# Graph attention over a dense adjacency with a checked fast path

A Trainium2 kernel in raw Bass, and a series of changes to it. Each change is traced through the code, then its result is given.

The kernel normalises x, projects it with the weights, and computes attention whose leaky-ReLU exponentials factor into row and column terms. Setup leaves `whe`, `aw`, `row` and `q_col` in SBUF; then 4 supertiles of 8 adjacency chunks stream through a four-slot ring. The scalar engine turns each chunk into fp8 sign codes, the tensor engine transposes them into banks 0 to 3, the vector engine multiplies the mask with `unmasked`, and the tensor engine accumulates in banks 4 to 7. GpSimd tallies whether all adjacency entries are 0 or 1 and forms the output rows of the first three supertiles; a flag selects a general path if some entry is not or a range test fails. Counting semaphores such as `coded`, `transposed`, `masked` and `mm_done` order the engines.

## The inputs

The reference program's inputs, by name, type and shape:

~~~text
x: float32 [4096, 128]
adj: float32 [4096, 4096]
L0_gnn_W: float32 [128, 128]
L0_gnn_a: float32 [256]
L1_gnn_W: float32 [128, 128]
L1_gnn_B: float32 [128]
~~~

## The kernel

This version passes the check below.

~~~python
import concourse.bass as bass
from concourse import mybir
from contextlib import ExitStack
REDUCE_MAX = bass.bass_isa.ReduceOp.max
N, D, P = 4096, 128, 128
NB = N // P
HR = 512
NH = N // HR
NS = NH // 2
KB = HR // P
CW = 1024
CPS = 2 * N // CW
AR = 4
GW = 4
GPC = CW // (GW * P)
GPS = N // (GW * P)
UPS = 2 * GPS
CR = 4
E1 = D + 1
E2 = D + 2
XO = 8
BPO = NB // XO
AQ = 4
BPQ = NB // AQ
MOMENTS_AHEAD = 3
TB = 4
WR = 2
MR = 2
POOL_STEPS = 12
G0_STEPS = 18
G1_STEPS = 6
RECIPROCAL_MAX = 1.0e18
TINY = 1.0e-30
EPS = 1e-5
SLOPE = 0.2
RANGE = 20.0
MASKED = -3.0e38
BELOW_ONE = 1.0 - 2.0 ** -24
def gnn_program(nc, x, adj, w0, a0, w1, b1, out):
    fp32, fp8, i32 = mybir.dt.float32, mybir.dt.float8e4, mybir.dt.int32
    ALU, ACT, AX = mybir.AluOpType, mybir.ActivationFunctionType, mybir.AxisListType
    adj_chunks = adj.rearrange("(s p k) (c n) -> s c p k n", k=KB, p=P, n=CW)
    adj_tiles = adj.rearrange("(s p k) n -> s k p n", p=P, k=KB)
    x_octants = x.rearrange("(o p k) d -> o p k d", p=P, k=KB)
    out_halves = out.rearrange("(s p k) d -> s p k d", k=KB, p=P)
    out_tiles = out.rearrange("(s p k) d -> s k p d", k=KB, p=P)
    adj_diagonal = [bass.AP(adj.tensor, adj.offset + k * (N + 1), [[KB * (N + 1), P], [HR * (N + 1), NH]])
                    for k in range(KB)]
    ctx = ExitStack()
    with ctx:
        def sb(name, shape, dt=fp32):
            return ctx.enter_context(nc.sbuf_tensor(name, shape, dt))
        def sem(name):
            return ctx.enter_context(nc.semaphore(name))
        ring = sb("adj_ring", [P, AR, KB * CW])
        x_sb = sb("x_sb", [P, NB, D])
        hT = sb("hT", [P, N])
        whe = sb("whe", [P, NB, E2])
        aw = sb("aw", [P, NB, E1])
        row = sb("row", [P, N])
        unmasked = sb("unmasked", [P, MR, GW, 2 * HR])
        weights = [hT[:, n * GW * HR:(n + 1) * GW * HR] for n in range(WR)]
        codes = sb("codes", [P, CR, KB * CW], fp8)
        summed = sb("summed", [P, 2, KB, E1])
        rden = sb("rden", [P, 2, KB])
        ident = sb("ident", [P, P])
        offdiag = sb("offdiag", [P, P])
        w0_sb = sb("w0_sb", [P, E2])
        w0T = sb("w0T", [P, D])
        a_sb = sb("a_sb", [P, 2])
        ones = sb("ones", [P, P])
        stats = sb("stats", [P, NB, 6])
        mv = sb("mv", [P, NB, 2])
        std = sb("std", [P, NB])
        rstd = sb("rstd", [P, NB])
        eps_t = sb("eps_t", [P, 1])
        below_one = sb("below_one", [P, 1])
        minus_one = sb("minus_one", [P, 1])
        q_col = sb("q_col", [P, NB])
        diag = sb("diag", [P, NB])
        sd_sum = sb("sd_sum", [P, NB])
        pair_ii = sb("pair_ii", [P, NB])
        w_self = sb("w_self", [P, NB])
        w_diag = sb("w_diag", [P, NB])
        ends = sb("ends", [P, 4])
        ends_all = sb("ends_all", [P, 4])
        neg_dmax = sb("neg_dmax", [P, 1])
        signs = sb("signs", [P, CPS])
        sizes = sb("sizes", [P, CPS])
        entries = sb("entries", [P, CPS // 2])
        excess = sb("excess", [P, 2, CPS // 2])
        excess_sum = sb("excess_sum", [P, CPS // 2])
        plain = sb("plain", [P, CPS // 2])
        plain_all = sb("plain_all", [P, 1])
        end_max = sb("end_max", [P, 1])
        good = sb("good", [P, 1])
        bad = sb("bad", [P, 1])
        bad_all = sb("bad_all", [P, 1])
        flag = sb("flag", [P, 1], i32)
        w1_sb = sb("w1_sb", [P, D])
        b1_sb = sb("b1_sb", [P, D])
        s_tile = sb("s_tile", [P, 1])
        top = sb("top", [P, 1])
        top_s = sb("top_s", [P, 1])
        top_l = sb("top_l", [P, 1])
        neg_top = sb("neg_top", [P, 1])
        den = sb("den", [P, 1])
        x1_tile = sb("x1_tile", [P, D])
        h2 = sb("h2", [P, D])
        h2T = sb("h2T", [P, D])
        code_words = codes[:, :, :].bitcast(fp32).rearrange("p c (k n) -> p c k n", k=KB)
        g_adj, g_score, g_weight, g_wT = (ring[:, n, :] for n in range(4))
        g_diag_d = unmasked[:, 0, 0, 0:KB * P]
        msg = aw[:, :, 0:D]
        def hn_block(b):
            return unmasked[:, b // 16, b % 16 // 4, b % 4 * P:(b % 4 + 1) * P]
        bank = [ctx.enter_context(nc.psum_tensor(f"bank{n}", [P, 512], fp32)) for n in range(8)]
        tr_bank = [bank[n][:, :].bitcast(fp8).rearrange("p (i e) -> p e i", e=GW) for n in range(TB)]
        def acc_of(h, k):
            return bank[4 + 2 * h + k // 2][:, (k % 2) * E1:(k % 2 + 1) * E1]
        w_loaded, a_loaded, diag_loaded = sem("w_loaded"), sem("a_loaded"), sem("diag_loaded")
        x_loaded = [sem(f"x_loaded{o}") for o in range(XO)]
        adj_ready = [sem(f"adj_ready{c}") for c in range(AR)]
        consts_set, ident_set = sem("consts_set"), sem("ident_set")
        w0T_done, w0T_copied, wa_done, wa_copied = (
            sem(n) for n in ("w0T_done", "w0T_copied", "wa_done", "wa_copied"))
        stats_set, moments_set, std_set, rstd_set, hn_done, hT_done, hT_copied = (
            sem(n) for n in ("stats_set", "moments_set", "std_set", "rstd_set", "hn_done", "hT_done", "hT_copied"))
        whe_done, whe_copied, s_spread, s_row_low, s_row_high, row_set = (
            sem(n) for n in ("whe_done", "whe_copied", "s_spread", "s_row_low", "s_row_high", "row_set"))
        ends_step, ends_reduced, dmax_set, a_set, q_set, aw_set, sd_set, pair_done, self_step = (
            sem(n) for n in ("ends_step", "ends_reduced", "dmax_set", "a_set", "q_set", "aw_set", "sd_set",
                             "pair_done", "self_step"))
        end_max_set = sem("end_max_set")
        transposed, unmasked_set, masked, mm_done, coded, summed_up = (
            sem(n) for n in ("transposed", "unmasked_set", "masked", "mm_done", "coded", "summed_up"))
        summed_set, rden_set, pool_step, finished, rows_free = (
            sem(n) for n in ("summed_set", "rden_set", "pool_step", "finished", "rows_free"))
        verdict_step, bad_reduced, flag_set = sem("verdict_step"), sem("bad_reduced"), sem("flag_set")
        g_w1, g_b1, g_loaded, g_diag, g_drow, g_drow_set = (
            sem(n) for n in ("g_w1", "g_b1", "g_loaded", "g_diag", "g_drow", "g_drow_set"))
        g0_vec, g0_exp, g0_tr, g0_ev, g0_mm, g0_std, g0_h2tr, g0_h2T, g0_msg = (
            sem(n) for n in ("g0_vec", "g0_exp", "g0_tr", "g0_ev", "g0_mm", "g0_std", "g0_h2tr",
                             "g0_h2T", "g0_msg"))
        g1_loaded, g1_vec, g1_act, g1_tr, g1_ev, g1_mm, g1_row_free = (
            sem(n) for n in ("g1_loaded", "g1_vec", "g1_act", "g1_tr", "g1_ev", "g1_mm", "g1_row_free"))
        block = ctx.enter_context(nc.Block())
        @block.sync
        def _(sp):
            sp.dma_start(w0_sb[:, 0:D], w0).then_inc(w_loaded, 16)
            with nc.allow_non_contiguous_dma(reason="256 values"):
                sp.dma_start(a_sb[:, :], a0.rearrange("(c d) -> d c", c=2)).then_inc(a_loaded, 16)
            def load_chunk(s, idx):
                half = s * 2 + idx % 2
                sp.dma_start(ring[:, idx % AR, :].rearrange("p (k n) -> p k n", k=KB),
                             adj_chunks[half, idx // 2]).then_inc(adj_ready[idx % AR], 16)
            def load_into_used_slot(s, idx):
                sp.wait_ge(summed_up, s * CPS + idx - AR + 1)
                load_chunk(s, idx)
            sp.nop().then_inc(rows_free, 2 * 16)
            def store(s, h):
                half = s * 2 + h
                sp.wait_ge(finished, half + 1)
                sp.dma_start(out_halves[half], summed[:, h, :, 0:D]).then_inc(rows_free, 16)
            for o in range(XO):
                sp.dma_start(x_sb[:, o * BPO:(o + 1) * BPO, :], x_octants[o]).then_inc(x_loaded[o], 16)
            load_chunk(0, 0)
            with nc.allow_non_contiguous_dma(reason="4096 values"):
                for k in range(KB):
                    sp.dma_start(diag[:, :].rearrange("p (s k) -> p k s", k=KB)[:, k, :],
                                 adj_diagonal[k]).then_inc(diag_loaded, 16)
            for idx in range(1, AR):
                load_chunk(0, idx)
            for idx in range(AR, CPS):
                load_into_used_slot(0, idx)
            with sp.Fori(1, NS) as s:
                for idx in range(CPS):
                    load_into_used_slot(s, idx)
                for h in range(2):
                    store(s - 1, h)
            for h in range(2):
                store(NS - 1, h)
            sp.wait_ge(rows_free, 16 * (NH + 2))
            sp.wait_ge(flag_set, 1)
            general = sp.value_load(flag[0:1, 0:1])
            with sp.If(general != 0):
                sp.dma_start(w1_sb[:, :], w1).then_inc(g_w1, 16)
                sp.dma_start(b1_sb[:, :], b1.partition_broadcast(P)).then_inc(g_b1, 16)
                def load_row_tile(sup, k):
                    if not (isinstance(sup, int) and sup + k == 0):
                        sp.wait_ge(g0_vec, G0_STEPS * (sup * KB + k - 1) + 1)
                    sp.dma_start(g_adj, adj_tiles[sup, k]).then_inc(g_loaded, 16)
                def store_and_load(sup, k, before):
                    sp.wait_ge(g1_vec, G1_STEPS * (sup * KB + k))
                    sp.dma_start(out_tiles[before], summed[:, 0, 0, 0:D]).then_inc(g1_row_free, 16)
                    sp.dma_start(g_adj, adj_tiles[sup, k]).then_inc(g1_loaded, 16)
                for k in range(KB):
                    load_row_tile(0, k)
                with sp.Fori(1, NH) as sup:
                    for k in range(KB):
                        load_row_tile(sup, k)
                sp.nop().then_inc(g1_row_free, 16)
                sp.wait_ge(g0_vec, G0_STEPS * (NB - 1) + 1)
                sp.dma_start(g_adj, adj_tiles[0, 0]).then_inc(g1_loaded, 16)
                for k in range(1, KB):
                    store_and_load(0, k, (0, k - 1))
                with sp.Fori(1, NH) as sup:
                    store_and_load(sup, 0, (sup - 1, KB - 1))
                    for k in range(1, KB):
                        store_and_load(sup, k, (sup, k - 1))
                sp.wait_ge(g1_vec, G1_STEPS * NB)
                sp.dma_start(out_tiles[NH - 1, KB - 1], summed[:, 0, 0, 0:D]).then_inc(g1_row_free, 16)
                sp.wait_ge(g1_row_free, 16 * (NB + 1))
        @block.gpsimd
        def _(pool):
            nc.gpsimd.memset(ident[:, :], 0.0).then_inc(consts_set, 1)
            nc.gpsimd.memset(offdiag[:, :], 1.0).then_inc(consts_set, 1)
            nc.gpsimd.memset(ones[:, :], 1.0).then_inc(consts_set, 1)
            nc.gpsimd.memset(eps_t[:, :], EPS).then_inc(consts_set, 1)
            nc.gpsimd.memset(below_one[:, :], BELOW_ONE).then_inc(consts_set, 1)
            nc.gpsimd.memset(minus_one[:, :], -1.0).then_inc(consts_set, 1)
            nc.gpsimd.memset(entries[:, :], float(KB * CW)).then_inc(consts_set, 1)
            nc.gpsimd.memset(excess_sum[:, :], 0.0).then_inc(consts_set, 1)
            pool.wait_ge(consts_set, 8)
            for tile, fill in ((ident, 1.0), (offdiag, 0.0)):
                nc.gpsimd.affine_select(out=tile[:, :], in_=tile[:, :], compare_op=ALU.not_equal, fill=fill,
                                        base=0, pattern=[[-1, P]], channel_multiplier=1).then_inc(ident_set, 1)
            pool.wait_ge(ends_step, 4)
            nc.gpsimd.partition_all_reduce(ends_all[:, :], ends[:, :], P,
                                           REDUCE_MAX).then_inc(ends_reduced, 1)
            pool.wait_ge(a_set, 1)
            for q in range(AQ):
                quarter = slice(q * BPQ, (q + 1) * BPQ)
                nc.gpsimd.tensor_tensor(aw[:, quarter, 0:D], whe[:, quarter, 0:D],
                                        aw[:, quarter, D:D + 1].broadcast_to([P, BPQ, D]), ALU.mult).then_inc(aw_set, 1)
            def tally(s, part):
                done = part * (CPS // 2)
                chunks = slice(done, done + CPS // 2)
                pool.wait_ge(summed_up, s * CPS + done + CPS // 2)
                nc.gpsimd.tensor_tensor(excess[:, part, :], sizes[:, chunks], sizes[:, chunks],
                                        ALU.add).then_inc(pool_step, 1)
                pool.wait_ge(pool_step, s * POOL_STEPS + 4 * part + 1)
                pool.wait_ge(coded, s * CPS + done + CPS // 2)
                nc.gpsimd.tensor_tensor(excess[:, part, :], excess[:, part, :], signs[:, chunks],
                                        ALU.add).then_inc(pool_step, 1)
                pool.wait_ge(pool_step, s * POOL_STEPS + 4 * part + 2)
                nc.gpsimd.tensor_tensor(excess[:, part, :], excess[:, part, :], entries[:, :],
                                        ALU.subtract).then_inc(pool_step, 1)
                pool.wait_ge(pool_step, s * POOL_STEPS + 4 * part + 3)
                nc.gpsimd.tensor_tensor(excess[:, part, :], excess[:, part, :], excess[:, part, :],
                                        ALU.mult).then_inc(pool_step, 1)
            def add_up(part):
                nc.gpsimd.tensor_tensor(excess_sum[:, :], excess_sum[:, :], excess[:, part, :],
                                        ALU.add).then_inc(pool_step, 1)
            def output_rows(s, h):
                pool.wait_ge(rden_set, s * 2 + h + 1)
                nc.gpsimd.tensor_tensor(summed[:, h, :, 0:D], summed[:, h, :, 0:D],
                                        rden[:, h, :].rearrange("p (k o) -> p k o", o=1).broadcast_to([P, KB, D]),
                                        ALU.mult).then_inc(pool_step, 1)
                pool.wait_ge(pool_step, s * POOL_STEPS + 9 + 2 * h)
                add_up(h)
                nc.gpsimd.tensor_tensor(summed[:, h, :, 0:D], summed[:, h, :, 0:D],
                                        x_sb[:, bass.ds((s * 2 + h) * KB, KB), :], ALU.add).then_inc(finished, 1)
            with pool.Fori(0, NS - 1) as s:
                tally(s, 0)
                tally(s, 1)
                output_rows(s, 0)
                output_rows(s, 1)
            tally(NS - 1, 0)
            tally(NS - 1, 1)
            for part in range(2):
                pool.wait_ge(pool_step, (NS - 1) * POOL_STEPS + 8 + part)
                add_up(part)
            pool.wait_ge(verdict_step, 4)
            nc.gpsimd.partition_all_reduce(bad_all[:, :], bad[:, :], P,
                                           REDUCE_MAX).then_inc(bad_reduced, 1)
        @block.tensor
        def _(pe):
            pe.wait_ge(ident_set, 2)
            pe.wait_ge(w_loaded, 16)
            nc.tensor.transpose(bank[7][:, 0:D], w0_sb[:, 0:D], ident[:, :]).then_inc(w0T_done, 1)
            pe.wait_ge(w0T_copied, 1)
            pe.wait_ge(a_loaded, 16)
            nc.tensor.matmul(bank[6][:, 0:2], w0T[:, :], a_sb[:, :], start=True, stop=True).then_inc(wa_done, 1)
            def transpose_h(n):
                pe.wait_ge(hn_done, n + 1)
                if n >= 2:
                    pe.wait_ge(hT_copied, n - 1)
                for b in range(4):
                    last = nc.tensor.transpose(bank[n % 2][:, b * P:(b + 1) * P],
                                               hn_block(4 * n + b), ident[:, :])
                last.then_inc(hT_done, 1)
            def project(n):
                pe.wait_ge(hT_copied, n + 1)
                for half in range(2):
                    if n >= 1:
                        pe.wait_ge(whe_copied, 2 * n - 1 + half)
                    for b in range(2):
                        nb = 4 * n + 2 * half + b
                        last = nc.tensor.matmul(bank[2 + half][:, b * E2:(b + 1) * E2], hT[:, nb * P:(nb + 1) * P],
                                                w0_sb[:, :], start=(b == 0), stop=(b == 1), skip_group_check=True)
                    last.then_inc(whe_done, 1)
            def spread_s(n):
                pe.wait_ge(whe_copied, 2 * n + 2)
                if n >= 4:
                    pe.wait_ge(s_row_low, n - 3)
                for b in range(4):
                    last = nc.tensor.transpose(bank[4 + n % 4][:, b * P:(b + 1) * P],
                                               whe[:, 4 * n + b, D:D + 1].broadcast_to([P, P]), ident[:, :])
                last.then_inc(s_spread, 1)
            transpose_h(0)
            pe.wait_ge(wa_copied, 1)
            for n in range(NB // 4):
                if n + 1 < NB // 4:
                    transpose_h(n + 1)
                if n >= 1 and n + 1 < NB // 4:
                    spread_s(n - 1)
                project(n)
            spread_s(NB // 4 - 2)
            spread_s(NB // 4 - 1)
            pe.wait_ge(hT_copied, NB // 4)
            pe.wait_ge(whe_copied, NB // 2)
            pe.wait_ge(s_row_high, 4)
            def transpose_unit(s, u, first):
                idx, part = u // 4 * 2 + u % 2, u // 2 % 2
                if part == 0:
                    pe.wait_ge(coded, s * CPS + idx + 1)
                if not first or u >= TB:
                    pe.wait_ge(masked, s * UPS + u - TB + 1)
                for k in range(KB):
                    last = nc.tensor.transpose(bank[u % TB][:, k * P:(k + 1) * P],
                                               code_words[:, idx % CR, k, part * P:(part + 1) * P], ident[:, :])
                last.then_inc(transposed, 1)
            def multiply_unit(s, u, first, blocks=range(GW)):
                g, h = u // 2, u % 2
                if g == 0 and not first:
                    pe.wait_ge(summed_set, s * 2 - 1 + h)
                pe.wait_ge(masked, s * UPS + u + 1)
                for e in blocks:
                    jb = GW * g + e
                    if first and h == 0 and jb % BPQ == 0:
                        pe.wait_ge(aw_set, jb // BPQ + 1)
                    for k in range(KB):
                        last = nc.tensor.matmul(acc_of(h, k),
                                                weights[u % WR][:, e * HR + k * P:e * HR + (k + 1) * P],
                                                aw[:, jb, :], start=(jb == 0 and k % 2 == 0), stop=(jb == NB - 1),
                                                skip_group_check=True)
                if e == GW - 1:
                    last.then_inc(mm_done, 1)
            def supertile(s, first, last):
                for u in range(1 if first else 0, UPS):
                    if u + 2 < UPS:
                        transpose_unit(s, u + 2, first)
                    elif not last:
                        transpose_unit(s + 1, u + 2 - UPS, False)
                    multiply_unit(s, u, first)
            transpose_unit(0, 0, True)
            multiply_unit(0, 0, True, range(1))
            transpose_unit(0, 1, True)
            multiply_unit(0, 0, True, range(1, GW))
            transpose_unit(0, 2, True)
            supertile(0, True, False)
            with pe.Fori(1, NS - 1) as s:
                supertile(s, False, False)
            supertile(NS - 1, False, True)
            def general_transposes(tr, ev, t):
                for n in range(8):
                    if n >= 4:
                        pe.wait_ge(ev, t * 8 + n - 3)
                    for b in range(4):
                        jb = 4 * n + b
                        last = nc.tensor.transpose(bank[n % 4][:, b * P:(b + 1) * P],
                                                   g_weight[:, jb * P:(jb + 1) * P], ident[:, :])
                    last.then_inc(tr, 1)
            pe.wait_ge(flag_set, 1)
            general = pe.value_load(flag[0:1, 0:1])
            with pe.If(general != 0):
                for n in range(8):
                    pe.wait_ge(g_diag, n + 1)
                    if n >= 2:
                        pe.wait_ge(g_drow_set, n - 1)
                    nc.tensor.matmul(bank[n % 2][:, :], ones[:, :], g_diag_d, start=True, stop=True).then_inc(g_drow, 1)
                pe.wait_ge(g_drow_set, 8)
                pe.wait_ge(g_w1, 16)
                with pe.Fori(0, NB) as t:
                    pe.wait_ge(g0_exp, t + 1)
                    general_transposes(g0_tr, g0_ev, t)
                    pe.wait_ge(g0_ev, t * 8 + 8)
                    for jb in range(NB):
                        last = nc.tensor.matmul(bank[4][:, 0:D], g_wT[:, jb * P:(jb + 1) * P], whe[:, jb, 0:D],
                                                start=(jb == 0), stop=(jb == NB - 1))
                    last.then_inc(g0_mm, 1)
                    pe.wait_ge(g0_vec, G0_STEPS * t + G0_STEPS - 1)
                    nc.tensor.transpose(bank[5][:, 0:P], h2[:, :], ident[:, :]).then_inc(g0_h2tr, 1)
                    pe.wait_ge(g0_h2T, t + 1)
                    nc.tensor.matmul(bank[6][:, 0:D], h2T[:, :], w1_sb[:, :],
                                     start=True, stop=True).then_inc(g0_msg, 1)
                pe.wait_ge(g0_vec, G0_STEPS * NB)
                with pe.Fori(0, NB) as t:
                    pe.wait_ge(g1_vec, G1_STEPS * t + 5)
                    general_transposes(g1_tr, g1_ev, t)
                    pe.wait_ge(g1_ev, t * 8 + 8)
                    for jb in range(NB):
                        last = nc.tensor.matmul(bank[4][:, 0:D], g_wT[:, jb * P:(jb + 1) * P], msg[:, jb, :],
                                                start=(jb == 0), stop=(jb == NB - 1))
                    last.then_inc(g1_mm, 1)
        @block.scalar
        def _(act):
            act.wait_ge(consts_set, 8)
            def deviations(o):
                octant = slice(o * BPO, (o + 1) * BPO)
                act.wait_ge(moments_set, o + 1)
                nc.scalar.activation(std[:, octant], mv[:, octant, 1], ACT.Sqrt,
                                     bias=eps_t[:, :]).then_inc(std_set, 1)
            def rectify(n):
                act.wait_ge(hT_done, n + 1)
                nc.scalar.activation(hT[:, n * 512:(n + 1) * 512], bank[n % 2][:, :],
                                     ACT.Relu).then_inc(hT_copied, 1)
            def s_row(n):
                act.wait_ge(s_spread, n + 1)
                nc.scalar.activation(row[:, n * 512:(n + 1) * 512], bank[4 + n][:, :],
                                     ACT.Copy).then_inc(s_row_low, 1)
            def q_of_blocks(blocks):
                nc.scalar.activation(q_col[:, blocks], whe[:, blocks, D + 1], ACT.Exp,
                                     scale=-(1 - SLOPE)).then_inc(q_set, 1)
            def r_row(nodes):
                nc.scalar.activation(row[:, nodes], row[:, nodes], ACT.Exp, scale=-(1 - SLOPE)).then_inc(row_set, 1)
            def await_chunk(s, idx, first):
                act.wait_ge(adj_ready[idx % AR], (s * 2 + idx // AR + 1) * 16)
                if not first or idx >= CR:
                    act.wait_ge(transposed, s * UPS + idx // 2 * 4 + idx % 2 - 5)
                if idx == 0 and not first:
                    act.wait_ge(pool_step, s * POOL_STEPS - POOL_STEPS + 2)
                if idx == CPS // 2 and not first:
                    act.wait_ge(pool_step, s * POOL_STEPS - POOL_STEPS + 6)
            def code_entries(idx):
                nc.scalar.activation(codes[:, idx % CR], ring[:, idx % AR, :], ACT.Sign, bias=below_one[:, :], scale=-1.0,
                                     accum_out=signs[:, idx:idx + 1], saturate=False).then_inc(coded, 1)
            def sum_entries(idx):
                nc.scalar.activation(ring[:, idx % AR, :], ring[:, idx % AR, :], ACT.Abs,
                                     accum_out=sizes[:, idx:idx + 1]).then_inc(summed_up, 1)
            def supertile(s, first, last):
                for idx in range(CPS):
                    if idx + 2 < CPS:
                        await_chunk(s, idx + 2, first)
                    elif not last:
                        await_chunk(s + 1, idx + 2 - CPS, False)
                    sum_entries(idx)
                    if idx + 2 < CPS or not last:
                        code_entries((idx + 2) % CPS)
                    if first and idx == 1:
                        act.wait_ge(s_row_low, 4)
                        act.wait_ge(s_row_high, 4)
                        r_row(slice(2 * HR, N))
            def copy_projection(n):
                for half in range(2):
                    act.wait_ge(whe_done, 2 * n + half + 1)
                    nb = 4 * n + 2 * half
                    nc.scalar.activation(whe[:, nb:nb + 2, :],
                                         bank[2 + half][:, 0:2 * E2].rearrange("p (b n) -> p b n", b=2),
                                         ACT.Copy).then_inc(whe_copied, 1)
            for o in range(MOMENTS_AHEAD):
                deviations(o)
            rectify(0)
            for n in range(NB // 4 - 1):
                if n + MOMENTS_AHEAD < XO:
                    deviations(n + MOMENTS_AHEAD)
                rectify(n + 1)
                if 1 <= n <= 4:
                    s_row(n - 1)
                copy_projection(n)
            act.wait_ge(s_row_low, 2)
            r_row(slice(0, 2 * HR))
            q_of_blocks(slice(0, BPQ))
            copy_projection(NB // 4 - 1)
            act.wait_ge(whe_copied, NB // 2)
            q_of_blocks(slice(BPQ, NB))
            await_chunk(0, 0, True)
            code_entries(0)
            act.wait_ge(dmax_set, 1)
            nc.scalar.activation(aw[:, :, D], whe[:, :, D + 1], ACT.Exp, bias=neg_dmax[:, :]).then_inc(a_set, 1)
            await_chunk(0, 1, True)
            code_entries(1)
            act.wait_ge(sd_set, 1)
            nc.scalar.activation(pair_ii[:, :], sd_sum[:, :], ACT.Exp, scale=-(1 - SLOPE)).then_inc(pair_done, 1)
            supertile(0, True, False)
            with act.Fori(1, NS - 1) as s:
                supertile(s, False, False)
            supertile(NS - 1, False, True)
            def general_copies(tr, ev, t):
                for n in range(8):
                    act.wait_ge(tr, t * 8 + n + 1)
                    nc.scalar.activation(g_wT[:, n * 512:(n + 1) * 512], bank[n % 4][:, :],
                                         ACT.Copy).then_inc(ev, 1)
            act.wait_ge(flag_set, 1)
            general = act.value_load(flag[0:1, 0:1])
            with act.If(general != 0):
                for n in range(8):
                    act.wait_ge(g_drow, n + 1)
                    nc.scalar.activation(row[:, n * 512:(n + 1) * 512], bank[n % 2][:, :],
                                         ACT.Copy).then_inc(g_drow_set, 1)
                with act.Fori(0, NB) as t:
                    act.wait_ge(g0_vec, G0_STEPS * t + 10)
                    nc.scalar.activation(g_weight, g_score, ACT.Exp, bias=neg_top[:, :],
                                         accum_out=den[:, :]).then_inc(g0_exp, 1)
                    general_copies(g0_tr, g0_ev, t)
                    act.wait_ge(g0_vec, G0_STEPS * t + 15)
                    nc.scalar.activation(std[:, 0:1], mv[:, 0, 1:2], ACT.Sqrt,
                                         bias=eps_t[:, :]).then_inc(g0_std, 1)
                    act.wait_ge(g0_h2tr, t + 1)
                    nc.scalar.activation(h2T[:, :], bank[5][:, 0:P], ACT.Relu).then_inc(g0_h2T, 1)
                with act.Fori(0, NB) as t:
                    act.wait_ge(g1_vec, G1_STEPS * t + 4)
                    nc.scalar.activation(g_weight, g_score, ACT.Square, bias=minus_one[:, :]).then_inc(g1_act, 1)
                    act.wait_ge(g1_act, t * 2 + 1)
                    nc.scalar.activation(g_score, g_weight, ACT.Exp, scale=-2.0).then_inc(g1_act, 1)
                    general_copies(g1_tr, g1_ev, t)
        @block.vector
        def _(dve):
            dve.wait_ge(consts_set, 8)
            dve.wait_ge(w0T_done, 1)
            nc.vector.tensor_copy(w0T[:, :], bank[7][:, 0:D]).then_inc(w0T_copied, 1)
            def moments(o):
                blocks = range(o * BPO, (o + 1) * BPO)
                dve.wait_ge(x_loaded[o], 16)
                for b in blocks:
                    last = nc.vector.bn_stats(stats[:, b, :], x_sb[:, b, :])
                last.then_inc(stats_set, 1)
                dve.wait_ge(stats_set, o + 1)
                for b in blocks:
                    last = nc.vector.bn_aggr(mv[:, b, :], stats[:, b, :])
                last.then_inc(moments_set, 1)
            def normalise(o):
                octant = slice(o * BPO, (o + 1) * BPO)
                dve.wait_ge(std_set, o + 1)
                nc.vector.reciprocal(rstd[:, octant], std[:, octant]).then_inc(rstd_set, 1)
                dve.wait_ge(rstd_set, o + 1)
                for b in range(o * BPO, (o + 1) * BPO):
                    last = nc.vector.tensor_scalar(hn_block(b), x_sb[:, b, :], mv[:, b, 0:1], rstd[:, b:b + 1],
                                                   ALU.subtract, ALU.mult)
                last.then_inc(hn_done, 1)
            moments(0)
            dve.wait_ge(wa_done, 1)
            nc.vector.tensor_copy(w0_sb[:, D:D + 2], bank[6][:, 0:2]).then_inc(wa_copied, 1)
            for o in range(1, MOMENTS_AHEAD):
                moments(o)
            for o in range(XO):
                normalise(o)
                if o + MOMENTS_AHEAD < XO:
                    moments(o + MOMENTS_AHEAD)
            def self_edges():
                dve.wait_ge(pair_done, 1)
                nc.vector.tensor_scalar(w_self[:, :], pair_ii[:, :], 1.0, None, ALU.max).then_inc(self_step, 1)
                dve.wait_ge(self_step, 1)
                dve.wait_ge(diag_loaded, 16 * KB)
                nc.vector.scalar_tensor_tensor(w_diag[:, :], diag[:, :], 0.0, w_self[:, :],
                                               ALU.is_le, ALU.mult).then_inc(self_step, 1)
                dve.wait_ge(self_step, 2)
            def unmask_columns(s, g, e):
                jb = GW * g + e
                return nc.vector.tensor_scalar(unmasked[:, g % MR, e, :], row[:, bass.ds(s * (2 * HR), 2 * HR)],
                                               q_col[:, jb:jb + 1], 1.0, ALU.mult, ALU.max)
            def await_unmasked_slot(s, g, first):
                if not first or g >= MR:
                    dve.wait_ge(masked, s * UPS + 2 * (g - MR + 1))
            def await_unit(s, u, first):
                dve.wait_ge(transposed, s * UPS + u + 1)
                dve.wait_ge(unmasked_set, s * GPS + u // 2 + 1)
                if not first or u >= WR:
                    dve.wait_ge(mm_done, s * UPS + u - WR + 1)
            def mask_unit(u):
                g, h = u // 2, u % 2
                nc.vector.scalar_tensor_tensor(weights[u % WR].rearrange("p (e i) -> p e i", e=GW), tr_bank[u % TB],
                                               0.0, unmasked[:, g % MR, :, h * HR:(h + 1) * HR],
                                               ALU.is_lt, ALU.mult).then_inc(masked, 1)
            def finish_half(s, h, first):
                half = s * 2 + h
                dve.wait_ge(mm_done, s * UPS + UPS - 1 + h)
                if not first:
                    dve.wait_ge(rows_free, (s + 1) * 32)
                for k in range(KB):
                    last = nc.vector.scalar_tensor_tensor(summed[:, h, k, :], aw[:, bass.ds(half * KB + k, 1), :],
                                                          w_diag[:, bass.ds(half * KB + k, 1)], acc_of(h, k),
                                                          ALU.mult, ALU.add)
                last.then_inc(summed_set, 1)
                dve.wait_ge(summed_set, half + 1)
                nc.vector.reciprocal(rden[:, h, :], summed[:, h, :, D]).then_inc(rden_set, 1)
            def judge():
                def verdict(ins, n):
                    ins.then_inc(verdict_step, 1)
                    dve.wait_ge(verdict_step, n)
                dve.wait_ge(pool_step, (NS - 1) * POOL_STEPS + 10)
                verdict(nc.vector.tensor_scalar(plain[:, :], excess_sum[:, :], 0.0, None, ALU.is_equal), 1)
                verdict(nc.vector.tensor_reduce(plain_all[:, :], plain[:, :], AX.X, ALU.min), 2)
                dve.wait_ge(end_max_set, 1)
                verdict(nc.vector.tensor_scalar(good[:, :], end_max[:, :], RANGE, plain_all[:, :],
                                                ALU.is_le, ALU.mult), 3)
                verdict(nc.vector.tensor_scalar(bad[:, :], good[:, :], -1.0, 1.0, ALU.mult, ALU.add), 4)
                dve.wait_ge(bad_reduced, 1)
                nc.vector.tensor_copy(flag[:, :], bad_all[:, :]).then_inc(flag_set, 1)
            def supertile(s, first, last):
                for u in range(UPS):
                    g, h = u // 2, u % 2
                    if g + 1 < GPS or not last:
                        ahead = (s, g + 1, first) if g + 1 < GPS else (s + 1, 0, False)
                        if h == 0:
                            await_unmasked_slot(*ahead)
                            if first and g + 1 == GPS:
                                dve.wait_ge(row_set, 2)
                        if u == 1 and not first:
                            await_unit(s, u, first)
                            unmask_columns(ahead[0], ahead[1], 2)
                        else:
                            unmask_columns(ahead[0], ahead[1], 2 * h)
                            await_unit(s, u, first)
                        if u == 1 and not first:
                            mask_unit(u)
                            finish_half(s - 1, 1, first=False)
                            unmask_columns(ahead[0], ahead[1], 3).then_inc(unmasked_set, 1)
                            continue
                        behind = unmask_columns(ahead[0], ahead[1], 2 * h + 1)
                        if h == 1:
                            behind.then_inc(unmasked_set, 1)
                    else:
                        await_unit(s, u, first)
                    mask_unit(u)
                    if first and u == 2:
                        self_edges()
                    if u == 0 and not first:
                        finish_half(s - 1, 0, first=False)
                if last:
                    judge()
                    for h in range(2):
                        finish_half(s, h, first=False)
                        dve.wait_ge(rden_set, s * 2 + h + 1)
                        for k in range(KB):
                            rows = nc.vector.scalar_tensor_tensor(summed[:, h, k, 0:D], summed[:, h, k, 0:D],
                                                                  rden[:, h, k:k + 1],
                                                                  x_sb[:, (s * 2 + h) * KB + k, :],
                                                                  ALU.mult, ALU.add)
                        rows.then_inc(finished, 1)
            def s_row(n):
                dve.wait_ge(s_spread, n + 1)
                nc.vector.tensor_copy(row[:, n * 512:(n + 1) * 512], bank[n][:, :]).then_inc(s_row_high, 1)
            for n in range(4, 7):
                s_row(n)
            dve.wait_ge(q_set, 1)
            dve.wait_ge(row_set, 1)
            dve.wait_ge(hT_done, NB // 4)
            unmask_columns(0, 0, 0)
            dve.wait_ge(whe_copied, NB // 2)
            for n, (col, op, neg) in enumerate(((D + 1, ALU.max, False), (D + 1, ALU.min, True),
                                                (D, ALU.max, False), (D, ALU.min, True))):
                nc.vector.tensor_reduce(ends[:, n:n + 1], whe[:, :, col], AX.X, op, negate=neg).then_inc(ends_step, 1)
            nc.vector.tensor_tensor(sd_sum[:, :], whe[:, :, D], whe[:, :, D + 1], ALU.add).then_inc(sd_set, 1)
            s_row(7)
            unmask_columns(0, 0, 1)
            dve.wait_ge(ends_reduced, 1)
            nc.vector.tensor_scalar(neg_dmax[:, :], ends_all[:, 0:1], -1.0, None, ALU.mult).then_inc(dmax_set, 1)
            nc.vector.tensor_reduce(end_max[:, :], ends_all[:, :], AX.X, ALU.max).then_inc(end_max_set, 1)
            unmask_columns(0, 0, 2)
            unmask_columns(0, 0, 3).then_inc(unmasked_set, 1)
            dve.wait_ge(q_set, 2)
            supertile(0, True, False)
            with dve.Fori(1, NS - 1) as s:
                supertile(s, False, False)
            supertile(NS - 1, False, True)
            dve.wait_ge(flag_set, 1)
            general = dve.value_load(flag[0:1, 0:1])
            with dve.If(general != 0):
                for n in range(8):
                    if n >= 1:
                        dve.wait_ge(g_drow, n)
                    nc.vector.tensor_tensor(g_diag_d.rearrange("p (k i) -> p k i", k=KB),
                                            ident[:, :].rearrange("p (o i) -> p o i", o=1).broadcast_to([P, KB, P]),
                                            whe[:, KB * n:KB * (n + 1), D + 1:E2].broadcast_to([P, KB, P]),
                                            ALU.mult).then_inc(g_diag, 1)
                dve.wait_ge(g_drow_set, 8)
                dve.wait_ge(g_b1, 16)
                with dve.Fori(0, NB) as t:
                    def step(ins, n):
                        ins.then_inc(g0_vec, 1)
                        dve.wait_ge(g0_vec, G0_STEPS * t + n)
                    dve.wait_ge(g_loaded, t * 16 + 16)
                    step(nc.vector.tensor_scalar(g_score.rearrange("p (s k q) -> p s q k", s=NH, k=KB),
                                                 g_adj.rearrange("p (s q k) -> p s q k", s=NH, k=KB),
                                                 0.0, MASKED, ALU.is_le, ALU.mult), 1)
                    own = g_score[:, bass.ds(t * P, P)]
                    step(nc.vector.tensor_tensor(own, own, offdiag[:, :], ALU.mult), 2)
                    step(nc.vector.tensor_tensor(g_score, g_score, row[:, :], ALU.add), 3)
                    step(nc.vector.tensor_scalar(s_tile[:, :], whe[:, bass.ds(t, 1), D], 1.0, None, ALU.mult), 4)
                    step(nc.vector.tensor_reduce(top[:, :], g_score, AX.X, ALU.max), 5)
                    step(nc.vector.tensor_scalar(g_score, g_score, s_tile[:, :], None, ALU.add), 6)
                    step(nc.vector.scalar_tensor_tensor(g_score, g_score, SLOPE, g_score, ALU.mult, ALU.max), 7)
                    step(nc.vector.tensor_tensor(top_s[:, :], top[:, :], s_tile[:, :], ALU.add), 8)
                    step(nc.vector.scalar_tensor_tensor(top_l[:, :], top_s[:, :], SLOPE, top_s[:, :],
                                                        ALU.mult, ALU.max), 9)
                    step(nc.vector.tensor_scalar(neg_top[:, :], top_l[:, :], -1.0, None, ALU.mult), 10)
                    dve.wait_ge(g0_exp, t + 1)
                    step(nc.vector.reciprocal(rden[:, 0, 0:1], den[:, :]), 11)
                    dve.wait_ge(g0_mm, t + 1)
                    step(nc.vector.scalar_tensor_tensor(x1_tile[:, :], bank[4][:, 0:D], rden[:, 0, 0:1],
                                                        x_sb[:, bass.ds(t, 1), :], ALU.mult, ALU.add), 12)
                    step(nc.vector.bn_stats(stats[:, 0, :], x1_tile[:, :]), 13)
                    nc.vector.tensor_scalar(x_sb[:, bass.ds(t, 1), :], x1_tile[:, :], 1.0, None, ALU.mult).then_inc(g0_vec, 1)
                    step(nc.vector.bn_aggr(mv[:, 0, :], stats[:, 0, :]), 15)
                    dve.wait_ge(g0_std, t + 1)
                    step(nc.vector.reciprocal(rstd[:, 0:1], std[:, 0:1]), 16)
                    step(nc.vector.tensor_scalar(h2[:, :], x1_tile[:, :], mv[:, 0, 0:1], rstd[:, 0:1],
                                                 ALU.subtract, ALU.mult), 17)
                    dve.wait_ge(g0_msg, t + 1)
                    step(nc.vector.tensor_tensor(msg[:, bass.ds(t, 1), :], bank[6][:, 0:D], b1_sb[:, :], ALU.add), 18)
                with dve.Fori(0, NB) as t:
                    def step(ins, n):
                        ins.then_inc(g1_vec, 1)
                        dve.wait_ge(g1_vec, G1_STEPS * t + n)
                    dve.wait_ge(g1_loaded, t * 16 + 16)
                    step(nc.vector.tensor_scalar(g_wT, g_adj, 0.0, TINY, ALU.is_equal, ALU.mult), 1)
                    step(nc.vector.tensor_tensor(g_weight, g_adj, g_wT, ALU.add), 2)
                    step(nc.vector.reciprocal(g_wT, g_weight), 3)
                    step(nc.vector.tensor_scalar(g_score.rearrange("p (s k q) -> p s q k", s=NH, k=KB),
                                                 g_wT.rearrange("p (s q k) -> p s q k", s=NH, k=KB),
                                                 RECIPROCAL_MAX, -RECIPROCAL_MAX, ALU.min, ALU.max), 4)
                    dve.wait_ge(g1_act, t * 2 + 2)
                    for c in range(NH):
                        columns = slice(c * HR, (c + 1) * HR)
                        last = nc.vector.scalar_tensor_tensor(
                            g_weight[:, columns].rearrange("p (k q) -> p k q", k=KB),
                            g_adj[:, columns].rearrange("p (q k) -> p k q", k=KB), 1.0,
                            g_score[:, columns].rearrange("p (k q) -> p k q", k=KB), ALU.is_lt, ALU.mult)
                    step(last, 5)
                    dve.wait_ge(g1_mm, t + 1)
                    dve.wait_ge(g1_row_free, t * 16 + 16)
                    step(nc.vector.tensor_tensor(summed[:, 0, 0, 0:D], bank[4][:, 0:D], x_sb[:, bass.ds(t, 1), :],
                                                 ALU.add), 6)
_INS = ["x", "adj", "L0_gnn_W", "L0_gnn_a", "L1_gnn_W", "L1_gnn_B"]
def kernel(**inputs):
    import numpy as np
    import concourse.bacc as bacc
    from concourse.bass_utils import run_bass_kernel_spmd
    nc = bacc.Bacc("TRN2", target_bir_lowering=False, num_devices=1)
    arrays, args = {}, []
    for name in _INS:
        a = np.ascontiguousarray(inputs[name])
        arrays[f"in_{name}"] = a
        args.append(nc.dram_tensor(f"in_{name}", a.shape, mybir.dt.from_np(a.dtype), kind="ExternalInput").ap())
    args.append(nc.dram_tensor("out_0", (N, D), mybir.dt.float32, kind="ExternalOutput").ap())
    gnn_program(nc, *args)
    return run_bass_kernel_spmd(nc, [arrays], core_ids=[0]).results[0]["out_0"]
~~~

## The check

Each version is built for the chip and then run in the instruction-level simulator with its race detector on. The run must end, and the outputs must be finite and agree with the reference within bounds. A version can fail by a data race (a PSUM bank conflict among them), a semaphore race, a deadlock, NaN or inf, wrong values, a read of memory that it has not written, or a refusal by the build. The simulator fills memory that was never written with NaN and refuses most reads of bytes that still belong to an earlier tile.

## Change 1, to the kernel above

~~~diff
--- before.py
+++ after.py
@@ -22,6 +22,7 @@
 BPO = NB // XO
 AQ = 4
 BPQ = NB // AQ
+WARM_BEFORE = 8
 MOMENTS_AHEAD = 3
 TB = 4
 WR = 2
@@ -124,8 +125,8 @@
         consts_set, ident_set = sem("consts_set"), sem("ident_set")
         w0T_done, w0T_copied, wa_done, wa_copied = (
             sem(n) for n in ("w0T_done", "w0T_copied", "wa_done", "wa_copied"))
-        stats_set, moments_set, std_set, rstd_set, hn_done, hT_done, hT_copied = (
-            sem(n) for n in ("stats_set", "moments_set", "std_set", "rstd_set", "hn_done", "hT_done", "hT_copied"))
+        warmed, stats_set, moments_set, std_set, rstd_set, hn_done, hT_done, hT_copied = (
+            sem(n) for n in ("warmed", "stats_set", "moments_set", "std_set", "rstd_set", "hn_done", "hT_done", "hT_copied"))
         whe_done, whe_copied, s_spread, s_row_low, s_row_high, row_set = (
             sem(n) for n in ("whe_done", "whe_copied", "s_spread", "s_row_low", "s_row_high", "row_set"))
         ends_step, ends_reduced, dmax_set, a_set, q_set, aw_set, sd_set, pair_done, self_step = (
@@ -318,6 +319,11 @@
                 project(n)
             spread_s(NB // 4 - 2)
             spread_s(NB // 4 - 1)
+            def keep_warm(products, done):
+                for _ in range(products):
+                    last = nc.tensor.matmul(bank[0][:, 0:P], ones[:, :], ident[:, :], start=True, stop=True)
+                last.then_inc(warmed, 1)
+                pe.wait_ge(warmed, done)
             pe.wait_ge(hT_copied, NB // 4)
             pe.wait_ge(whe_copied, NB // 2)
             pe.wait_ge(s_row_high, 4)
@@ -354,6 +360,7 @@
                     elif not last:
                         transpose_unit(s + 1, u + 2 - UPS, False)
                     multiply_unit(s, u, first)
+            keep_warm(WARM_BEFORE, 1)
             transpose_unit(0, 0, True)
             multiply_unit(0, 0, True, range(1))
             transpose_unit(0, 1, True)
@@ -472,7 +479,6 @@
             act.wait_ge(s_row_low, 2)
             r_row(slice(0, 2 * HR))
             q_of_blocks(slice(0, BPQ))
-            copy_projection(NB // 4 - 1)
             act.wait_ge(whe_copied, NB // 2)
             q_of_blocks(slice(BPQ, NB))
             await_chunk(0, 0, True)
@@ -610,6 +616,8 @@
                         if u == 1 and not first:
                             await_unit(s, u, first)
                             unmask_columns(ahead[0], ahead[1], 2)
+                        elif first:
+                            unmask_columns(ahead[0], ahead[1], 2 * h)
                         else:
                             unmask_columns(ahead[0], ahead[1], 2 * h)
                             await_unit(s, u, first)
@@ -621,6 +629,8 @@
                         behind = unmask_columns(ahead[0], ahead[1], 2 * h + 1)
                         if h == 1:
                             behind.then_inc(unmasked_set, 1)
+                        if first:
+                            await_unit(s, u, first)
                     else:
                         await_unit(s, u, first)
                     mask_unit(u)
@@ -642,8 +652,14 @@
             def s_row(n):
                 dve.wait_ge(s_spread, n + 1)
                 nc.vector.tensor_copy(row[:, n * 512:(n + 1) * 512], bank[n][:, :]).then_inc(s_row_high, 1)
-            for n in range(4, 7):
-                s_row(n)
+            s_row(4)
+            s_row(5)
+            for half in range(2):
+                dve.wait_ge(whe_done, NB // 2 - 1 + half)
+                nb = NB - 4 + 2 * half
+                nc.vector.tensor_copy(whe[:, nb:nb + 2, :],
+                                      bank[2 + half][:, 0:2 * E2].rearrange("p (b n) -> p b n", b=2)).then_inc(whe_copied, 1)
+            s_row(6)
             dve.wait_ge(q_set, 1)
             dve.wait_ge(row_set, 1)
             dve.wait_ge(hT_done, NB // 4)
~~~

The change adds warming matmuls into `bank[0]`, moves the last projection's copy from the scalar to the vector engine, and puts `await_unit` after both `unmask_columns` calls in the first supertile. Two things are to be checked: whether `keep_warm` writes `bank[0]` only when no other engine uses it, and whether each `whe_copied` threshold implies the particular copies its waiter needs.

Bank 0 is filled by `transpose_h` for even n and read by `rectify`. The call `keep_warm(WARM_BEFORE, 1)` stands behind `pe.wait_ge(hT_copied, NB // 4)`, so all 8 `rectify` reads are over. The next writer, `transpose_unit(0, 0, True)`, follows `pe.wait_ge(warmed, done)` on the same queue, and the vector engine reads the bank only after `transposed`. Bank 0 is safe.

The scalar calls `copy_projection(0)` to `copy_projection(6)` give `whe_copied` 14 increments. The first half of `project(7)` waits for 13 and raises `whe_done` to 15. The new vector copy at half 0 waits for that 15; the `s_row(5)` in front of it needs `spread_s(5)`, which asked for only 12 copies.

The second half of `project(7)` waits for 14, meant as the scalar engine's read of `bank[3]`. Thirteen scalar increments and one vector increment also make 14. The tensor engine can then overwrite `bank[3]` while `copy_projection(6)` has still to read it: the threshold has two possible sources, and `whe_copied` is raced.

Verdict: it fails with a semaphore race.

Result: the version failed with a semaphore race.

~~~text
SemaphoreRace: DVE (I-2518) increments semaphore 130:whe_copied from 14 to 15 and is not ordered after PE (I-601)'s wait for it >= 14, which can be met by Activation (I-2080) (incremented it to 14) and also by this update: on hardware the wait may pass after either.
~~~

## Change 2, to the kernel above

~~~diff
--- before.py
+++ after.py
@@ -12,7 +12,6 @@
 CPS = 2 * N // CW
 AR = 4
 GW = 4
-GPC = CW // (GW * P)
 GPS = N // (GW * P)
 UPS = 2 * GPS
 CR = 4
@@ -126,8 +125,8 @@
             sem(n) for n in ("w0T_done", "w0T_copied", "wa_done", "wa_copied"))
         stats_set, moments_set, std_set, rstd_set, hn_done, hT_done, hT_copied = (
             sem(n) for n in ("stats_set", "moments_set", "std_set", "rstd_set", "hn_done", "hT_done", "hT_copied"))
-        whe_done, whe_copied, s_spread, s_row_low, s_row_high, row_set = (
-            sem(n) for n in ("whe_done", "whe_copied", "s_spread", "s_row_low", "s_row_high", "row_set"))
+        whe_done, whe_copied, whe_last_copied, s_spread, s_row_low, s_row_high, row_set = (
+            sem(n) for n in ("whe_done", "whe_copied", "whe_last_copied", "s_spread", "s_row_low", "s_row_high", "row_set"))
         ends_step, ends_reduced, dmax_set, a_set, q_set, aw_set, sd_set, pair_done, self_step = (
             sem(n) for n in ("ends_step", "ends_reduced", "dmax_set", "a_set", "q_set", "aw_set", "sd_set",
                              "pair_done", "self_step"))
@@ -301,7 +300,10 @@
                                                 w0_sb[:, :], start=(b == 0), stop=(b == 1), skip_group_check=True)
                     last.then_inc(whe_done, 1)
             def spread_s(n):
-                pe.wait_ge(whe_copied, 2 * n + 2)
+                if n + 1 < NB // 4:
+                    pe.wait_ge(whe_copied, 2 * n + 2)
+                else:
+                    pe.wait_ge(whe_last_copied, 2)
                 if n >= 4:
                     pe.wait_ge(s_row_low, n - 3)
                 for b in range(4):
@@ -319,7 +321,7 @@
             spread_s(NB // 4 - 2)
             spread_s(NB // 4 - 1)
             pe.wait_ge(hT_copied, NB // 4)
-            pe.wait_ge(whe_copied, NB // 2)
+            pe.wait_ge(whe_last_copied, 2)
             pe.wait_ge(s_row_high, 4)
             def transpose_unit(s, u, first):
                 idx, part = u // 4 * 2 + u % 2, u // 2 % 2
@@ -441,6 +443,12 @@
                                      accum_out=sizes[:, idx:idx + 1]).then_inc(summed_up, 1)
             def supertile(s, first, last):
                 for idx in range(CPS):
+                    if first and idx < 2:
+                        sum_entries(idx)
+                        if idx == 0:
+                            await_chunk(0, 3, True)
+                            code_entries(3)
+                        continue
                     if idx + 2 < CPS:
                         await_chunk(s, idx + 2, first)
                     elif not last:
@@ -448,10 +456,11 @@
                     sum_entries(idx)
                     if idx + 2 < CPS or not last:
                         code_entries((idx + 2) % CPS)
-                    if first and idx == 1:
-                        act.wait_ge(s_row_low, 4)
-                        act.wait_ge(s_row_high, 4)
-                        r_row(slice(2 * HR, N))
+                    if first and 4 <= idx < 4 + NS - 1:
+                        if idx == 4:
+                            act.wait_ge(s_row_low, 4)
+                            act.wait_ge(s_row_high, 4)
+                        r_row(slice((idx - 3) * 2 * HR, (idx - 2) * 2 * HR))
             def copy_projection(n):
                 for half in range(2):
                     act.wait_ge(whe_done, 2 * n + half + 1)
@@ -472,8 +481,8 @@
             act.wait_ge(s_row_low, 2)
             r_row(slice(0, 2 * HR))
             q_of_blocks(slice(0, BPQ))
-            copy_projection(NB // 4 - 1)
-            act.wait_ge(whe_copied, NB // 2)
+            act.wait_ge(whe_copied, NB // 2 - 2)
+            act.wait_ge(whe_last_copied, 2)
             q_of_blocks(slice(BPQ, NB))
             await_chunk(0, 0, True)
             code_entries(0)
@@ -483,6 +492,8 @@
             code_entries(1)
             act.wait_ge(sd_set, 1)
             nc.scalar.activation(pair_ii[:, :], sd_sum[:, :], ACT.Exp, scale=-(1 - SLOPE)).then_inc(pair_done, 1)
+            await_chunk(0, 2, True)
+            code_entries(2)
             supertile(0, True, False)
             with act.Fori(1, NS - 1) as s:
                 supertile(s, False, False)
@@ -642,13 +653,20 @@
             def s_row(n):
                 dve.wait_ge(s_spread, n + 1)
                 nc.vector.tensor_copy(row[:, n * 512:(n + 1) * 512], bank[n][:, :]).then_inc(s_row_high, 1)
-            for n in range(4, 7):
-                s_row(n)
+            s_row(4)
+            s_row(5)
+            for half in range(2):
+                dve.wait_ge(whe_done, NB // 2 - 1 + half)
+                nb = NB - 4 + 2 * half
+                nc.vector.tensor_copy(whe[:, nb:nb + 2, :],
+                                      bank[2 + half][:, 0:2 * E2].rearrange("p (b n) -> p b n", b=2)).then_inc(whe_last_copied, 1)
+            s_row(6)
             dve.wait_ge(q_set, 1)
             dve.wait_ge(row_set, 1)
             dve.wait_ge(hT_done, NB // 4)
             unmask_columns(0, 0, 0)
-            dve.wait_ge(whe_copied, NB // 2)
+            dve.wait_ge(whe_copied, NB // 2 - 2)
+            dve.wait_ge(whe_last_copied, 2)
             for n, (col, op, neg) in enumerate(((D + 1, ALU.max, False), (D + 1, ALU.min, True),
                                                 (D, ALU.max, False), (D, ALU.min, True))):
                 nc.vector.tensor_reduce(ends[:, n:n + 1], whe[:, :, col], AX.X, op, negate=neg).then_inc(ends_step, 1)
~~~

The change gives the last projection's copy to the vector engine under `whe_last_copied`, codes chunks 2 and 3 earlier, splits the later `r_row` into three slices, and drops `GPC`. Two things are to be checked: whether every reader of the last four blocks of `whe` is ordered after their copy, and whether each slice of `row` is rewritten before `unmask_columns` reads it.

The scalar engine makes 14 increments of `whe_copied`, and the vector engine alone makes the 2 of `whe_last_copied`. The vector copies wait for `whe_done` 15 and 16, the halves of `project(7)`. Of the readers of blocks 28 to 31, `spread_s(7)`, `q_of_blocks(slice(BPQ, NB))` with the activation into `aw[:, :, D]` behind it, and the vector reductions and the sum into `sd_sum` follow a wait for `whe_last_copied` 2; GpSimd's products follow `a_set`. The tensor engine waits for the same 2 before units reuse banks 2 and 3.

The slices at idx 4, 5 and 6 raise `row_set` to 2, 3 and 4. Unit 14 of supertile 0 waits for 2 before reading columns 1024 to 2047. The next slice is read at unit 14 of supertile 1, after unit 13 needed `coded` 16. That increment follows every `r_row` on a queue which the Trainium skill's page "PSUM — Partial Sum Buffer" calls strict FIFO. The last slice is read a supertile later.

Chunks 0 to 2 are coded before `supertile`, 3 at idx 0, 4 onwards from idx 2, each once.

Verdict: it passes the check.

Result: the version passed the check.

## Change 3, on top of change 2

~~~diff
--- before.py
+++ after.py
@@ -12,6 +12,7 @@
 CPS = 2 * N // CW
 AR = 4
 GW = 4
+GPC = CW // (GW * P)
 GPS = N // (GW * P)
 UPS = 2 * GPS
 CR = 4
@@ -21,6 +22,7 @@
 BPO = NB // XO
 AQ = 4
 BPQ = NB // AQ
+WARM_BEFORE = 8
 MOMENTS_AHEAD = 3
 TB = 4
 WR = 2
@@ -443,12 +445,6 @@
                                      accum_out=sizes[:, idx:idx + 1]).then_inc(summed_up, 1)
             def supertile(s, first, last):
                 for idx in range(CPS):
-                    if first and idx < 2:
-                        sum_entries(idx)
-                        if idx == 0:
-                            await_chunk(0, 3, True)
-                            code_entries(3)
-                        continue
                     if idx + 2 < CPS:
                         await_chunk(s, idx + 2, first)
                     elif not last:
@@ -456,11 +452,10 @@
                     sum_entries(idx)
                     if idx + 2 < CPS or not last:
                         code_entries((idx + 2) % CPS)
-                    if first and 4 <= idx < 4 + NS - 1:
-                        if idx == 4:
-                            act.wait_ge(s_row_low, 4)
-                            act.wait_ge(s_row_high, 4)
-                        r_row(slice((idx - 3) * 2 * HR, (idx - 2) * 2 * HR))
+                    if first and idx == 1:
+                        act.wait_ge(s_row_low, 4)
+                        act.wait_ge(s_row_high, 4)
+                        r_row(slice(2 * HR, N))
             def copy_projection(n):
                 for half in range(2):
                     act.wait_ge(whe_done, 2 * n + half + 1)
@@ -492,8 +487,6 @@
             code_entries(1)
             act.wait_ge(sd_set, 1)
             nc.scalar.activation(pair_ii[:, :], sd_sum[:, :], ACT.Exp, scale=-(1 - SLOPE)).then_inc(pair_done, 1)
-            await_chunk(0, 2, True)
-            code_entries(2)
             supertile(0, True, False)
             with act.Fori(1, NS - 1) as s:
                 supertile(s, False, False)
@@ -621,6 +614,8 @@
                         if u == 1 and not first:
                             await_unit(s, u, first)
                             unmask_columns(ahead[0], ahead[1], 2)
+                        elif first:
+                            unmask_columns(ahead[0], ahead[1], 2 * h)
                         else:
                             unmask_columns(ahead[0], ahead[1], 2 * h)
                             await_unit(s, u, first)
@@ -632,6 +627,8 @@
                         behind = unmask_columns(ahead[0], ahead[1], 2 * h + 1)
                         if h == 1:
                             behind.then_inc(unmasked_set, 1)
+                        if first:
+                            await_unit(s, u, first)
                     else:
                         await_unit(s, u, first)
                     mask_unit(u)
~~~

The change restores the original scalar-engine `supertile` with its single later `r_row`, removes the early coding of chunk 2, delays `await_unit` in the first supertile, and defines two constants. Two things are to be checked: whether each chunk is coded once in the order that `coded` counts, and whether `await_unit` still precedes each `mask_unit` without waiting on anything that follows it.

`code_entries(0)` and `code_entries(1)` stand before `supertile`, and each idx then codes chunk idx + 2, so idx 0 to 7 give chunks 2 to 7 and, except in the last supertile, the next supertile's 0 and 1. Each is awaited before it is coded, and `coded` reaches idx + 1 exactly with chunk idx. Chunk 4 reuses slot 0 after `transposed` 3, which is unit 2, the last reader of chunk 0. The single `r_row(slice(2 * HR, N))` rewrites columns 1024 to 4095 and raises `row_set` to 2, so the vector wait at unit 14 covers every later slice.

With `first` true, both `unmask_columns` calls for group g + 1 come first, then `await_unit(s, u, first)`, then `mask_unit(u)`. The await asks for `transposed` u + 1, `unmasked_set` u // 2 + 1 and, from u = 2, `mm_done` u - 1. Unit u's transposes follow products that need masks only up to unit u - 3, or unit 0 for u = 1 and 2, and `mm_done` u - 1 needs unit u - 2's mask. Group g was completed a group earlier, so nothing awaited comes later. No line reads either constant.

Verdict: it passes the check.

Result: the version passed the check.
